# A change to a kernel

A Trainium2 kernel in raw Bass for eight cores. Each change is traced through the code before it is run; then its result is given, and at the end why.

## The inputs

From the reference program:

~~~python
kernel_name = 'mk_recurrent_d1_jaxref_1024_415e88'
~~~

The reference program's inputs, by name, type and shape, before any split over the cores:

~~~text
L0_attn_x: float32 [8, 4096, 1024]
L0_attn_W_qkv: float32 [1024, 3072]
L0_attn_b_qkv: float32 [3072]
L0_attn_ln_w: float32 [1024]
L0_attn_ln_b: float32 [1024]
L0_ffn_wqkv: float32 [2, 1024, 1536]
L0_ffn_q_scale: float32 [2, 64]
L0_ffn_k_scale: float32 [2, 64]
L0_ffn_wo: float32 [2, 512, 1024]
L0_ffn_ln_g: float32 [2, 1024]
L0_ffn_ln_b: float32 [2, 1024]
L0_ffn_w1: float32 [2, 1024, 5460]
L0_ffn_b1: float32 [2, 5460]
L0_ffn_w2: float32 [2, 2730, 1024]
L0_ffn_b2: float32 [2, 1024]
~~~

## The kernel

This version passes the check below. Parts that the changes do not touch are left out, as marked.

~~~python
import numpy as np
import ml_dtypes
import concourse.bass as bass
import concourse.mybir as mybir
from concourse.bass_utils import run_bass_kernel_spmd
from contextlib import ExitStack
F32 = mybir.dt.float32
BF16 = mybir.dt.bfloat16
AF = mybir.ActivationFunctionType
ALU = mybir.AluOpType
AX = mybir.AxisListType
NT = 4096
D = 1024
NKC = 8
WIN = 512
NW = NT // WIN
HEADS = 8
DH = 64
HID = 2730
PAIRS = 22
NTC = 8
NSTEP = 2 * NW
BF = ml_dtypes.bfloat16
def _host_consts():
# ... lines 25 to 27 left out
    half = np.arange(0, DH, 2, dtype=np.float64)
# ... lines 29 to 32 left out
    base = (half + 0.4 * DH) / (1.4 * DH)
    power = (t - NT // 2) / float(WIN // 2)
    scale = base[None, :] ** power[:, None]
    scale = np.concatenate([scale, scale], axis=-1)
# ... lines 37 to 41 left out
    jj = np.arange(128)[:, None]
# ... lines 43 to 45 left out
    past = np.where(jj >= r, 1.0, 0.0)
    fut = np.where(jj <= r, 1.0, 0.0)
    c["mask_pf"] = np.concatenate([past, fut], axis=1).astype(BF)
    c["eps_col"] = np.full((128, 1), 1.0e-5, np.float32)
    return c
# ... lines 51 to 57 stand in the diff
                                                         (128, D)))
    p["bqv_bc"] = rep(bq[2048:3072])
    p["lnw_bc"] = rep(inputs["L0_attn_ln_w"])
    p["lnb_bc"] = rep(inputs["L0_attn_ln_b"])
    wqkv = np.asarray(inputs["L0_ffn_wqkv"], np.float32)
    p["wqkv"] = np.ascontiguousarray(
# ... lines 64 to 125 left out
def fill_edges(n):
    per = [80 // (4 * nch(n))] * (4 * nch(n)) if 0 <= n < NSTEP else []
# ... lines 128 to 130 left out
        e.append(e[-1] + x)
    return e
# ... lines 133 to 143 stand in the diff
    dr = {}
# ... lines 145 to 151 stand in the diff
        ("qk_sc", [128, 2 * 4 * DH], F32), ("cols", [128, NCOLS], F32),
        ("ident_bf", [128, 128], BF16), ("ones_mean", [128, 128], BF16),
        ("tabs", [NW, 128, 4 * 4 * DH], F32),
        ("mask_band", [128, 384], F32), ("mask_pf", [128, 256], BF16),
        ("eps_col", [128, 1], F32),
    ]:
# ... lines 158 to 165 stand in the diff
        return nc.alloc_sbuf_tensor_at(name, shape, dtype, offset=base + off)
    def sem(name):
        return es.enter_context(nc.semaphore(name))
    yl = at("yl", [128, 4, NT], BF16, 0)
    yh = at("yh", [128, 4, NW, WIN + 1], BF16, 32768)
    o = 65600
    ident = at("ident", [128, 128], BF16, o)
    ones_m = at("ones_m", [128, 128], BF16, o + 256)
    mask_pf = at("c_mask_pf", [128, 256], BF16, o + 512)
    eps = at("c_eps", [128, 1], F32, o + 1024)
# ... lines 176 to 180 left out
    p2 = o + 3968
    R2 = p2
    W = [at(f"W{i}", [128, 8, 512], BF16, R2 + 8192 * i) for i in range(2)]
# ... lines 184 to 212 left out
    junk = at("p1junk", [128, D], BF16, o)
    xn_sb = [at(f"p1xn{i}", [128, D], BF16, o + 2048 + 2048 * i) for i in range(4)]
    x_sb = [at(f"p1x{i}", [128, D], F32, o + 10240 + 4096 * i) for i in range(8)]
    st = {nm: at(f"p1{nm}", [128, 32], F32, o + 43008 + 128 * i)
          for i, nm in enumerate(("s1", "s2", "nm", "m2", "var", "nb"))}
    ps2 = ExitStack()
# ... lines 219 to 260 stand in the diff
    d_c1 = [sem(f"d_c1{i}") for i in range(6)]
    d_c2 = [sem(f"d_c2{i}") for i in range(2)]
    d_wo = sem("d_wo")
    d_x = [sem(f"d_x{i}") for i in range(8)]
    p1_sq, p1_s1, p1_var, p1_ex, p1_nb, p1_xn, p1_tr, p1_ev = [
        sem(n) for n in ("p1_sq", "p1_s1", "p1_var", "p1_ex", "p1_nb", "p1_xn", "p1_tr", "p1_ev")]
    d_W = [sem(f"d_W{i}") for i in range(2)]
    d_tab = sem("d_tab")
    d_w1 = [sem(f"d_w1{i}") for i in range(4)]
    d_w2 = [sem(f"d_w2{i}") for i in range(2)]
    (pe_a, pe_t, pe_w1, pe_s, pe_pv, pe_wo, pe_st, pe_w2) = [sem(n) for n in (
        "pe_a", "pe_t", "pe_w1", "pe_s", "pe_pv", "pe_wo", "pe_st", "pe_w2")]
    (a_sq, a_cp, a_v, a_rs, a_ge, a_ex, a_dn, a_ysq, a_ln, a_h2) = [sem(n) for n in (
        "a_sq", "a_cp", "a_v", "a_rs", "a_ge", "a_ex", "a_dn", "a_ysq", "a_ln", "a_h2")]
    (v_ss, v_mx, v_ra, v_qn, v_tr, v_ff, v_mk, v_o, v_y, v_yc, v_ln, v_e, v_f, v_c0) = [
# ... lines 276 to 291 stand in the diff
    def flat(t):
        a = t[:]
        if len(a.shape) == 2:
            return a
        if len(a.shape) == 3:
# ... lines 297 to 306 left out
    def ntok(kc, t0, n):
        return ycur(kc, t0 // WIN, t0 % WIN, n)
# ... lines 309 to 317 left out
    def sp_W(sp, n, r):
# ... lines 319 to 327 left out
        sp.dma_start(out=flat(W[r % 2]), in_=dr["wqks"][n // NW, r]).then_inc(d_W[r % 2], 16)
    def sp_tab(sp, n):
        if n:
            sp.wait_ge(p_t2, n * 16)
        sp.dma_start(out=flat(tab), in_=dr["tabs"][n % NW]).then_inc(d_tab, 16)
    def sp_w1(sp, s, k):
# ... lines 334 to 338 left out
        sp.dma_start(out=flat(w1sl[K % 4]), in_=dr["w1s"][s // NW, k]).then_inc(d_w1[K % 4], 16)
    def sp_w2(sp, s, c):
        C = s * 8 + c
# ... lines 342 to 345 left out
        sp.dma_start(out=flat(w2sl[C % 2]), in_=dr["w2s"][s // NW, c]).then_inc(d_w2[C % 2], 16)
    def sp_prog(sp):
        for it in range(32):
            if it >= 8:
                sp.wait_ge(p1_xn, it - 7)
            sp.dma_start(out=x_sb[it % 8][:], in_=dr["x"][it * 128:(it + 1) * 128, :]
                         ).then_inc(d_x[it % 8], 16)
        sp_W(sp, 0, 0)
# ... lines 354 to 363 stand in the diff
                if s >= 0:
                    for k in range(4, 10):
                        sp_w1(sp, s, k)
# ... lines 367 to 372 stand in the diff
                for c in range(2):
                    sp_w2(sp, s, c)
            if n < NSTEP:
# ... lines 376 to 380 left out
            if n + 1 < NSTEP:
                sp_tab(sp, n + 1)
                sp_W(sp, n + 1, 0)
                sp_W(sp, n + 1, 1)
            if s >= 0:
# ... lines 386 to 425 stand in the diff
        pl.dma_start(out=flat(wo_sb), in_=dr["wo"][l]).then_inc(d_wo, 16)
    def pool_cast(pl, i):
        if i < 3:
            pl.dma_start(out=dr["wqks"][1, i], in_=dr["wqkv"][1, i]).then_inc(d_l1, 16)
        elif i < 9:
            a, b = (i - 3) * 4, min(PAIRS, (i - 2) * 4)
            pl.dma_start(out=dr["w1s"][1, a:b].rearrange("k p f -> (k p) f"),
                         in_=dr["w1"][1, a:b].rearrange("k p f -> (k p) f")).then_inc(d_l1, 16)
        elif i < 11:
            a = (i - 9) * 4
            pl.dma_start(out=dr["w2s"][1, a:a + 4].rearrange("k p f -> (k p) f"),
# ... lines 437 to 445 stand in the diff
        for r in range(3):
            pl.dma_start(out=dr["wqks"][0, r], in_=dr["wqkv"][0, r]).then_inc(d_cq, 16)
        pool_wo(pl, 0)
        for g in range(6):
            a, b = g * 4, min(PAIRS, g * 4 + 4)
            pl.dma_start(out=dr["w1s"][0, a:b].rearrange("k p f -> (k p) f"),
# ... lines 452 to 459 left out
        pl.memset(yh[:, :, 0, 0:1], 0.0).then_inc(ini, 1)
        pl.wait_ge(d_const, NCONST)
        for s in range(-1, NSTEP):
            n = s + 1
            if n >= NSTEP:
                break
# ... lines 466 to 474 stand in the diff
                pl.tensor_tensor(out=tab[:, i], in0=tab[:, i],
                                 in1=qk_sc[:, l, i, :].unsqueeze(1).to_broadcast([128, 4, DH]),
                                 op=ALU.mult).then_inc(p_tab, 1)
            pl.wait_ge(p_tab, 4 * n + 4)
            for i in range(8):
                I = n * 8 + i
                q4 = qc[i % 2][:].rearrange("p (h t c) -> p h t c", t=2, c=32)
# ... lines 482 to 487 left out
                pl.tensor_tensor(out=t1[:].rearrange("p (h d) -> p h d", d=DH),
                                 in0=qc[i % 2][:].rearrange("p (h d) -> p h d", d=DH),
                                 in1=ta.unsqueeze(1).to_broadcast([128, 8, DH]),
                                 op=ALU.mult).then_inc(p_t1, 1)
                for t in range(2):
                    pl.tensor_tensor(out=t4[:, :, t, :], in0=q4[:, :, 1 - t, :],
                                     in1=tb[:, 32 * t:32 * t + 32].unsqueeze(1)
                                     .to_broadcast([128, 8, 32]),
                                     op=ALU.mult).then_inc(p_t2, 1)
            for j, kc in enumerate(LN_POOL):
# ... lines 498 to 501 left out
                if j >= 2:
                    pl.wait_ge(a_h2, n * 8 + LN_ORDER.index(LN_POOL[j - 2]) + 1)
                pl.tensor_tensor(out=e[:], in0=hv(kc, n % NW, 0, 512), in1=rs[:],
                                 op=ALU.mult).then_inc(p_e, 1)
# ... lines 506 to 529 stand in the diff
        if k < 2:
            if s:
                pe.wait_ge(v_yc, s * 8 - 1 if k == 0 else s * 8)
        else:
            pe.wait_ge(v_ff, K - 1)
        for ga in range(2):
            if k == 0 and ga == 1 and s:
                pe.wait_ge(v_yc, s * 8)
            for j, kc in enumerate(LN_ORDER):
                if k == 0 and ga == 0:
                    pe.wait_ge(a_h2, s * 8 + j + 1)
                mm = pe.matmul(out=PS[:, 2 * (k % 2) + ga, :],
                               lhsT=w1sl[K % 4][:, kc, ga * 128:(ga + 1) * 128],
                               rhs=h2n[:, kc, :], start=(j == 0), stop=(j == 7))
            mm.then_inc(pe_w1, 1)
    def pe_unit(pe, n, u):
        r, tt = divmod(u, 4)
# ... lines 547 to 549 left out
        if u == 0:
            pe.wait_ge(a_h2, n * 8)
# ... lines 552 to 557 left out
        for kc in range(NKC):
            mm = pe.matmul(out=PS[:, 4 + u % 3, :], lhsT=hv(kc, w, tt * 128, 128),
                           rhs=W[r % 2][:, kc, :], start=(kc == 0), stop=(kc == NKC - 1))
        mm.then_inc(pe_a, 1)
    def pe_tr(pe, n, i):
# ... lines 563 to 566 left out
        for p in range(4):
            mm = pe.matmul(out=PS[:, 7, p * 128:(p + 1) * 128],
# ... lines 569 to 604 left out
    def pe_fill(pe, s, a, b):
        for m in range(a, b):
            c, fk = divmod(m, PAIRS)
            C = s * 8 + c
# ... lines 609 to 633 left out
        for kc in range(NKC):
# ... lines 635 to 640 left out
    def pe_prog(pe):
        pe.wait_ge(d_const, NCONST)
        for it in range(32):
# ... lines 644 to 646 left out
            for kc in range(NKC):
                mm = pe.matmul(out=PS[:, 2 * (it % 4) + kc // 4, (kc % 4) * 128:(kc % 4) * 128 + 128],
                               lhsT=xn_sb[it % 4][:, kc * 128:(kc + 1) * 128], rhs=ident[:],
                               start=True, stop=True)
            mm.then_inc(p1_tr, 1)
# ... lines 652 to 654 left out
        for s in range(-1, NSTEP):
# ... lines 656 to 686 left out
                pe_fill(pe, s, e[J + 2], e[J + 3])
            pe_stats(pe, n)
# ... lines 689 to 755 stand in the diff
            I = n * 8 + u
            act.wait_ge(pe_a, n * 12 + u + 1)
# ... lines 758 to 761 left out
            act.activation(out=sqb[u % 2][:], in_=S, func=AF.Square).then_inc(a_sq, 1)
# ... lines 763 to 765 left out
        else:
            tt = u - 8
# ... lines 768 to 770 left out
            dst = vt[(n % 2) * 4 + tt][:].rearrange("p g (b d) -> p g b d", d=DH)
# ... lines 772 to 774 left out
    def act_rs(act, n, b):
        B = 2 * n + b
        act.wait_ge(v_mx, B + 1)
        act.activation(out=ss[:, b], in_=ss[:, b], func=AF.Ln).then_inc(a_rs, 1)
        act.wait_ge(a_rs, 2 * B + 1)
        act.activation(out=ss[:, b], in_=ss[:, b], func=AF.Exp, scale=-0.5).then_inc(a_rs, 1)
    def act_pair(act, s, k):
# ... lines 782 to 785 left out
        act.activation(out=gel[k % 2][:], in_=PS[:, 2 * (k % 2), :], func=AF.Gelu,
                       bias=b1_c(s // NW, 0, k)).then_inc(a_ge, 1)
    def act_chunk(act, n, j):
# ... lines 789 to 797 left out
        act.activation(out=pT[(p % 2) * 5 + ci][:, :, a:e], in_=PS[:, b:b + 2, a:e], func=AF.Exp,
                       bias=negm[:, n // NW:n // NW + 1], scale=8.0).then_inc(a_ex, 1)
# ... lines 800 to 812 left out
        for kc in range(NKC):
# ... lines 814 to 824 left out
        for j, kc in enumerate(LN_ORDER):
# ... lines 826 to 837 left out
    def act_prog(act):
        act.wait_ge(d_const, NCONST)
        act.wait_ge(ini, 12)
        act.mul(out=negm[:], in_=negm[:], mul=-8.0).then_inc(ini, 1)
        for g in range(9):
            if g < 8:
                for it in range(4 * g, 4 * g + 4):
# ... lines 845 to 847 left out
                    act.activation(out=junk[:], in_=x_sb[it % 8][:], func=AF.Square,
                                   accum_out=st["s2"][:, it:it + 1]).then_inc(p1_sq, 1)
            if g >= 1:
                act.wait_ge(p1_nb, g)
                for it in range(4 * g - 4, 4 * g):
                    if it >= 4:
                        act.wait_ge(p1_tr, it - 3)
                    act.activation(out=xn_sb[it % 4][:], in_=x_sb[it % 8][:], func=AF.Identity,
                                   scale=st["var"][:, it:it + 1], bias=st["nb"][:, it:it + 1]
                                   ).then_inc(p1_xn, 1)
            if g < 8:
                gs = slice(4 * g, 4 * g + 4)
                act.wait_ge(p1_var, 3 * g + 3)
                act.activation(out=st["var"][:, gs], in_=st["var"][:, gs], func=AF.Ln,
                               bias=eps[:]).then_inc(p1_ex, 1)
                act.wait_ge(p1_ex, 2 * g + 1)
                act.activation(out=st["var"][:, gs], in_=st["var"][:, gs], func=AF.Exp,
                               scale=-0.5).then_inc(p1_ex, 1)
        act.wait_ge(ini, 13)
        for s in range(-1, NSTEP):
# ... lines 868 to 879 left out
            for j in range(4 * N):
                p, ci = divmod(j, N)
                act_chunk(act, n, j)
                if p and ci == N - 1:
                    act_den(act, n, p - 1)
# ... lines 885 to 938 stand in the diff
            dve.wait_ge(pe_w1, 2 * K + 2)
            dve.wait_ge(a_ge, K + 1)
            if k == 0 and s:
                dve.wait_ge(pe_w2, s * 8)
            dve.scalar_tensor_tensor(out=ffn[:, k, :], in0=PS[:, 2 * (k % 2) + 1, :],
                                     scalar=b1_c(s // NW, 1, k), in1=gel[k % 2][:],
                                     op0=ALU.add, op1=ALU.mult).then_inc(v_ff, 1)
# ... lines 946 to 992 left out
        (m0, m1), (c0, c1) = chunks_of(n)[ci][2:4]
# ... lines 994 to 1006 left out
    def dve_yc(dve, s, c):
        l, w = divmod(s, NW)
        C = s * 8 + c
# ... lines 1010 to 1016 left out
        kc = LN_DVE[i]
# ... lines 1018 to 1025 left out
    def dve_prog(dve):
# ... lines 1027 to 1037 left out
        for g in range(9):
# ... lines 1039 to 1045 left out
                dve.tensor_scalar(out=st["nm"][:, gs], in0=st["s1"][:, gs], scalar1=-1.0 / D,
                                  scalar2=0.0, op0=ALU.mult, op1=ALU.add).then_inc(p1_var, 1)
                dve.wait_ge(p1_var, 3 * g + 1)
                dve.tensor_mul(out=st["m2"][:, gs], in0=st["nm"][:, gs], in1=st["nm"][:, gs]
                               ).then_inc(p1_var, 1)
                dve.wait_ge(p1_var, 3 * g + 2)
                dve.wait_ge(p1_sq, 4 * g + 4)
                dve.scalar_tensor_tensor(out=st["var"][:, gs], in0=st["s2"][:, gs],
                                         scalar=1.0 / D, in1=st["m2"][:, gs], op0=ALU.mult,
                                         op1=ALU.subtract).then_inc(p1_var, 1)
            if g >= 1:
                for it in range(4 * g - 4, 4 * g):
                    dve.wait_ge(p1_tr, it + 1)
                    w, t0 = it // 4, (it % 4) * 128
                    for hl in range(2):
                        src = PS[:, 2 * (it % 4) + hl, :].rearrange("p (g t) -> p g t", t=128)
                        dst = (yl[:, :, it * 128:it * 128 + 128] if hl == 0
                               else yh[:, :, w, 1 + t0:1 + t0 + 128])
                        ev = dve.tensor_copy(out=dst, in_=src)
# ... lines 1065 to 1074 left out
        c0 = 1
        for s in range(-1, NSTEP):
# ... lines 1077 to 1088 left out
            for j in range(4 * N):
# ... lines 1090 to 1093 left out
                if s >= 0:
                    for c in groups_done(n, j):
                        dve.wait_ge(v_c0, c0)
# ... lines 1097 to 1101 left out
                    dve_yc(dve, s, c)
            dve_o(dve, n, 3)
            if s >= 0:
# ... lines 1105 to 1111 stand in the diff
                dve.tensor_tensor(out=y, in0=y, in1=PS[:, 2 + c % 2, :], op=ALU.add
                                  ).then_inc(v_y, 1)
            if s >= 0:
# ... lines 1115 to 1130 left out
            if s >= 0 and s % NW < NW - 1:
                dve.wait_ge(p_e, n * 3 + 3)
                dve.wait_ge(pe_st, n * 8 + 8)
                dve.wait_ge(v_yc, s * 8 + 8)
                dve_col0(dve, s % NW)
# ... lines 1136 to 1196 stand in the diff
    block.vector(dve_prog)
    block.gpsimd(pool_prog)
# ... lines 1199 to 1206 left out
def kernel(**inputs):
# ... lines 1208 to 1210 left out
    base = {}
# ... lines 1212 to 1223 left out
~~~

## The check

Each version is built for the chip and then run in the instruction-level simulator with its race detector on. The run must end, and the outputs must be finite and agree with the reference within bounds. A version can fail by a data race, a semaphore race, a deadlock, NaN or inf, wrong values, a read of memory that it has not written, or a refusal by the build. The simulator fills memory that was never written with NaN and refuses most reads of bytes that still belong to an earlier tile.

## Change 1, to the kernel above

~~~diff
--- before.py
+++ after.py
@@ -51,7 +51,9 @@
 def _pack_params(inputs):
     p = {}
     p["x_full"] = np.ascontiguousarray(inputs["L0_attn_x"], dtype=np.float32)
-    p["W_qkv"] = np.ascontiguousarray(inputs["L0_attn_W_qkv"], dtype=np.float32)
+    Wq = np.asarray(inputs["L0_attn_W_qkv"], np.float32)
+    p["W_qkv"] = np.ascontiguousarray(
+        Wq.reshape(8, 128, 3, D).transpose(2, 1, 0, 3).reshape(3, 128, 8 * D))
     bq = np.asarray(inputs["L0_attn_b_qkv"], dtype=np.float32)
     p["bqkv_cols"] = np.ascontiguousarray(bq[0:2048].reshape(16, 128).T)
     rep = lambda a: np.ascontiguousarray(np.broadcast_to(np.asarray(a, np.float32).reshape(1, D),
@@ -133,11 +135,20 @@
 def groups_done(n, pos):
     e = fill_edges(n)
     return [c for c in range(8) if e[pos] < 22 * (c + 1) <= e[pos + 1]]
-def nbands(tc):
-    return max(0, tc * 4 - 2)
-def bands(tc):
-    jjs = [j for j in range(tc * 4 - 2, tc * 4 + 2) if 0 <= j < 32]
-    return jjs + ([30, 31] if tc == NTC - 1 else [])
+PV_AT = {}
+S_AT = {}
+for _tc in range(NTC):
+    _tiles = [j for j in range(_tc * 4 - 2, _tc * 4 + 2) if j >= 0] + ([30, 31] if _tc == 7 else [])
+    for _i, _j in enumerate(_tiles):
+        S_AT[_tc * 24 + 17 + _i] = _j
+        PV_AT[(_tc + 1) * 24 + 1 + 4 * _i] = _j
+NG = 9 * 24 + 12
+def last_s(it):
+    g = [G for G, j in PV_AT.items() if j == it][0] + 1
+    return max([j + 1 for G, j in S_AT.items() if G < g])
+def t_before(jj):
+    g = [G for G, j in S_AT.items() if j == jj][0]
+    return max([j + 1 for G, j in PV_AT.items() if G + 1 <= g] + [0])
 def build_program():
     nc = bass.Bass("TRN2", target_bir_lowering=False)
     es = ExitStack()
@@ -145,7 +156,7 @@
     dr["x"] = nc.dram_tensor("x", [NT, D], F32, kind="ExternalInput").ap()
     dr["out"] = nc.dram_tensor("out", [NT, D], F32, kind="ExternalOutput").ap()
     for nm, shp, dt in [
-        ("W_qkv", [D, 3 * D], F32), ("bqkv_cols", [128, 16], F32),
+        ("W_qkv", [3, 128, 8 * D], F32), ("bqkv_cols", [128, 16], F32),
         ("bqv_bc", [128, D], F32), ("lnw_bc", [128, D], F32), ("lnb_bc", [128, D], F32),
         ("wqkv", [2, 3, 128, 4096], F32), ("wo", [2, 128, 4096], F32),
         ("w1", [2, PAIRS, 128, 2048], F32), ("w2", [2, 8, 128, PAIRS * 128], F32),
@@ -158,8 +169,8 @@
         dr[nm] = nc.dram_tensor(nm, shp, dt, kind="ExternalInput").ap()
     dr["w1s"] = nc.dram_tensor("w1s", [2, PAIRS, 128, 2048], BF16, kind="Internal").ap()
     dr["w2s"] = nc.dram_tensor("w2s", [2, 8, 128, PAIRS * 128], BF16, kind="Internal").ap()
-    dr["wqs"] = nc.dram_tensor("wqs", [D, 3 * D], BF16, kind="Internal").ap()
-    dr["xnTd"] = nc.dram_tensor("xnTd", [NKC, 128, NT], BF16, kind="Internal").ap()
+    dr["wqs"] = nc.dram_tensor("wqs", [3, 128, 8 * D], BF16, kind="Internal").ap()
+    dr["xnTd"] = nc.dram_tensor("xnTd", [NTC, 128, NKC, 512], BF16, kind="Internal").ap()
     dr["wqks"] = nc.dram_tensor("wqks", [2, 3, 128, 4096], BF16, kind="Internal").ap()
     base = -(-nc.sbuf_base // 32) * 32
     def at(name, shape, dtype, off):
@@ -219,42 +230,28 @@
     PS = ps2.enter_context(nc.psum_tensor("ps", [128, 8, 512], F32))
     ps2.close()
     ps3s = ExitStack()
-    ps3 = [ps3s.enter_context(nc.psum_tensor(f"ps3_{i}", [128, 512], F32)) for i in range(7)]
-    ps_tb3 = ps3s.enter_context(nc.psum_tensor("ps_tb3", [128, 1024], BF16))
+    for i in range(7):
+        ps3s.enter_context(nc.psum_tensor(f"ps_low{i}", [128, 512], F32))
+    T16 = ps3s.enter_context(nc.psum_tensor("ps_t16", [128, 1024], BF16))
     ps3s.close()
-    p3o = [p2]
-    def sb3(name, shape, dtype):
-        t = at(name, shape, dtype, p3o[0])
-        n = 4 if dtype == F32 else 2
-        for d in shape[1:]:
-            n *= d
-        p3o[0] += -(-n // 32) * 32
-        return t
-    lnw_bc = sb3("lnw_b", [128, 1024], F32)
-    lnb_bc = sb3("lnb_b", [128, 1024], F32)
-    bv_bc = sb3("bv_b", [128, 1024], F32)
-    mask_band = sb3("c_mask_band", [128, 384], F32)
-    bqkv_cols = sb3("c_bqkv_cols", [128, 16], F32)
-    x2_sb = [sb3(f"p3x2_{i}", [128, D], F32) for i in range(4)]
-    junk3 = sb3("p3junk", [128, D], BF16)
-    xnT2 = [[sb3(f"p3xnT{par}_{kc}", [128, 512], BF16) for kc in range(NKC)]
-            for par in range(2)]
-    qT3 = [sb3(f"p3qT{kc}", [128, 768], BF16) for kc in range(NKC)]
-    kT3 = [sb3(f"p3kT{kc}", [128, 768], BF16) for kc in range(NKC)]
-    v3 = [sb3(f"p3v{s}", [128, 1024], BF16) for s in range(8)]
-    wslab = [sb3(f"p3ws{i}", [128, 512], BF16) for i in range(8)]
-    vslab = [sb3(f"p3vs{i}", [128, 1024], BF16) for i in range(3)]
-    sT3 = [sb3(f"p3sT{i}", [128, 384], BF16) for i in range(4)]
-    s_nat = [sb3(f"p3sn{i}", [128, 1024], BF16) for i in range(2)]
-    t_half = sb3("p3th", [128, 512], BF16)
-    tmp3 = sb3("p3tmp", [128, 512], BF16)
-    g_sb = sb3("p3g", [128, 1024], BF16)
-    sg_sb = sb3("p3sg", [128, 1024], BF16)
-    out_sb = [sb3(f"p3out{i}", [128, D], F32) for i in range(2)]
-    osq = [sb3(f"osq{i}", [128, 1], F32) for i in range(2)]
-    orow = {nm: sb3(f"p3o{nm}", [128, 1], F32)
-            for nm in ("s1", "s1b", "mean", "m2", "var")}
-    assert base + p3o[0] <= nc.sbuf_usable_end
+    W3 = at("W3", [128, 3, NKC, D], BF16, R2)
+    xnT = [at(f"xnT{i}", [128, NKC, 512], BF16, R2 + 49152 + 8192 * i) for i in range(2)]
+    qT3 = at("qT3", [128, NKC, 768], BF16, R2 + 65536)
+    assert R2 + 77824 == o
+    kT3 = at("kT3", [128, NKC, 768], BF16, o)
+    v3 = [at(f"v3_{i}", [128, D], BF16, o + 12288 + 2048 * i) for i in range(8)]
+    sT3 = [at(f"sT3_{i}", [128, 384], BF16, o + 28672 + 768 * i) for i in range(6)]
+    lnw_bc = at("lnw_b", [128, D], F32, o + 33280)
+    lnb_bc = at("lnb_b", [128, D], F32, o + 37376)
+    bv_bc = at("bv_b", [128, D], F32, o + 41472)
+    x2 = [at(f"x2_{i}", [128, D], F32, o + 45568 + 4096 * i) for i in range(3)]
+    sn = [at(f"sn{i}", [128, D], BF16, o + 57856 + 2048 * i) for i in range(2)]
+    g_sb = at("g_sb", [128, D], BF16, o + 61952)
+    ost = {nm: [at(f"o{nm}{i}", [128, 1], F32, o + 64000 + 64 * i2 + 32 * i) for i in range(2)]
+           for i2, nm in enumerate(("s1", "s2", "mean", "m2", "var"))}
+    assert base + o + 64320 <= nc.sbuf_usable_end
+    mask_band = at("c_mask_band", [128, 384], F32, 65600 + 1664)
+    bqkv_cols = at("c_bqkv_cols", [128, 16], F32, 65600 + 3712)
     d_const, ini, d_spill, d_l1, d_wqs = [
         sem(n) for n in ("d_const", "ini", "d_spill", "d_l1", "d_wqs")]
     d_cq = sem("d_cq")
@@ -276,16 +273,15 @@
         sem(n) for n in ("v_ss", "v_mx", "v_ra", "v_qn", "v_tr", "v_ff", "v_mk", "v_o", "v_y",
                          "v_yc", "v_ln", "v_e", "v_f", "v_c0")]
     (p_tab, p_t1, p_t2, p_e, p_f) = [sem(n) for n in ("p_tab", "p_t1", "p_t2", "p_e", "p_f")]
-    d_row3 = sem("d_row3")
+    d_row3, d_mb = sem("d_row3"), sem("d_mb")
+    d_W3 = [sem(f"d_W3{i}") for i in range(3)]
     d_xn3 = [sem(f"d_xn3{i}") for i in range(2)]
-    d_x2 = [sem(f"d_x2{i}") for i in range(4)]
-    d_ws = [sem(f"d_ws{i}") for i in range(8)]
-    d_v3 = [sem(f"d_v3{i}") for i in range(3)]
-    d_out = [sem(f"d_out{i}") for i in range(2)]
-    (pe_q3, a_q3, pe_v3, v_v3, pe_bs, v_sT, pe_o3, a_os, ln_o, v_th, p_m3, p_a3,
-     pe_tb, a_si, v_sg, v_out) = [sem(n) for n in (
-         "pe_q3", "a_q3", "pe_v3", "v_v3", "pe_bs", "v_sT", "pe_o3", "a_os", "ln_o",
-         "v_th", "p_m3", "p_a3", "pe_tb", "a_si", "v_sg", "v_out")]
+    d_x2 = [sem(f"d_x2{i}") for i in range(3)]
+    d_out = [sem(f"d_out{i}") for i in range(3)]
+    (pe_q3, a_q3, v_v3, pe_bs, v_sT, pe_o3, v_s1, a_s2, v_st, a_st, v_sn, p_m3, p_a3,
+     pe_tb, a_si, v_out) = [sem(n) for n in (
+         "pe_q3", "a_q3", "v_v3", "pe_bs", "v_sT", "pe_o3", "v_s1", "a_s2", "v_st", "a_st",
+         "v_sn", "p_m3", "p_a3", "pe_tb", "a_si", "v_out")]
     CONSTS = [(ident, "ident_bf"), (ones_m, "ones_mean"), (mask_pf, "mask_pf"),
               (eps, "eps_col"), (cols, "cols"), (qk_sc, "qk_sc")]
     NCONST = 16 * len(CONSTS)
@@ -354,10 +350,11 @@
         sp_W(sp, 0, 1)
         sp_tab(sp, 0)
         sp.wait_ge(p1_ev, 32)
-        for kc in range(4):
-            sp.dma_start(out=dr["xnTd"][kc], in_=yl[:, kc, :]).then_inc(d_spill, 16)
-            sp.dma_start(out=dr["xnTd"][4 + kc].rearrange("p (w t) -> p w t", w=NW),
-                         in_=yh[:, kc, :, 1:WIN + 1]).then_inc(d_spill, 16)
+        for w in range(NW):
+            sp.dma_start(out=dr["xnTd"][w, :, 0:4, :], in_=yl[:, :, w * WIN:(w + 1) * WIN]
+                         ).then_inc(d_spill, 16)
+            sp.dma_start(out=dr["xnTd"][w, :, 4:8, :], in_=yh[:, :, w, 1:WIN + 1]
+                         ).then_inc(d_spill, 16)
         for s in range(-1, NSTEP):
             n = s + 1
             if n < NSTEP:
@@ -367,6 +364,19 @@
                 sp_W(sp, n, 2)
                 if n == NW:
                     sp.wait_ge(d_l1, 16 * 11)
+            else:
+                sp.wait_ge(a_h2, NSTEP * 8)
+                sp.wait_ge(d_spill, 256)
+                sp.wait_ge(d_wqs, 48)
+                sp.dma_start(out=W3[:, 0].rearrange("p k f -> p (k f)"), in_=dr["wqs"][0]
+                             ).then_inc(d_W3[0], 16)
+                for i in range(2):
+                    sp.dma_start(out=xnT[i][:], in_=dr["xnTd"][i]).then_inc(d_xn3[i], 16)
+                sp.dma_start(out=mask_band[:], in_=dr["mask_band"]).then_inc(d_mb, 16)
+                sp.dma_start(out=bqkv_cols[:], in_=dr["bqkv_cols"]).then_inc(d_mb, 16)
+                for r in range(1, 3):
+                    sp.dma_start(out=W3[:, r].rearrange("p k f -> p (k f)"), in_=dr["wqs"][r]
+                                 ).then_inc(d_W3[r], 16)
             if s >= 0:
                 for k in range(10 if n < NSTEP else 4, PAIRS):
                     sp_w1(sp, s, k)
@@ -386,40 +396,29 @@
                 for c in range(6, 8):
                     sp_w2(sp, s, c)
         sp.wait_ge(v_yc, 128)
-        sp.wait_ge(d_wqs, 128)
-        sp.wait_ge(d_row3, 80)
-        for kc in range(1, NKC, 2):
-            sp.dma_start(out=xnT2[0][kc][:], in_=dr["xnTd"][kc, :, 0:512]
-                         ).then_inc(d_xn3[0], 16)
-        for tc in range(NTC):
-            for g in range(4):
-                for kc in range(NKC):
-                    n = tc * 32 + g * 8 + kc
-                    if n >= 8:
-                        sp.wait_ge(pe_q3, n - 7)
-                    sp.dma_start(out=wslab[kc][:],
-                                 in_=dr["wqs"][kc * 128:(kc + 1) * 128, g * 512:(g + 1) * 512]
-                                 ).then_inc(d_ws[kc], 16)
-            for n in range(tc * 16, tc * 16 + 16):
-                if n >= 3:
-                    sp.wait_ge(pe_v3, n - 2)
-                kc = n % 8
-                sp.dma_start(out=vslab[n % 3][:],
-                             in_=dr["wqs"][kc * 128:(kc + 1) * 128, 2048:3072]
-                             ).then_inc(d_v3[n % 3], 16)
-            if tc + 1 < NTC:
-                if tc >= 1:
-                    sp.wait_ge(pe_v3, tc * 16)
-                for kc in range(1, NKC, 2):
-                    sp.dma_start(out=xnT2[(tc + 1) % 2][kc][:],
-                                 in_=dr["xnTd"][kc, :, (tc + 1) * 512:(tc + 2) * 512]
-                                 ).then_inc(d_xn3[(tc + 1) % 2], 16)
-            for it in bands(tc):
-                sp.wait_ge(v_out, it + 1)
-                sp.dma_start(out=dr["out"][it * 128:(it + 1) * 128, :], in_=out_sb[it % 2][:]
-                             ).then_inc(d_out[it % 2], 16)
-        sp.wait_ge(d_out[0], 16 * 16)
-        sp.wait_ge(d_out[1], 16 * 16)
+        for t, nm in [(bv_bc, "bqv_bc"), (lnw_bc, "lnw_bc"), (lnb_bc, "lnb_bc")]:
+            sp.dma_start(out=t[:], in_=dr[nm]).then_inc(d_row3, 16)
+        for it in range(3):
+            sp.dma_start(out=x2[it][:], in_=dr["x"][it * 128:(it + 1) * 128, :]
+                         ).then_inc(d_x2[it], 16)
+        for G in range(NG):
+            tc, g = divmod(G, 24)
+            if g == 4 and 1 <= tc < NTC - 1:
+                sp.wait_ge(pe_q3, tc * 24)
+                sp.dma_start(out=xnT[(tc + 1) % 2][:], in_=dr["xnTd"][tc + 1]
+                             ).then_inc(d_xn3[(tc + 1) % 2], 16)
+            it = PV_AT.get(G - 9)
+            if it is not None:
+                sp.wait_ge(v_out, 2 * it + 2)
+                sp.dma_start(out=dr["out"][it * 128:(it + 1) * 128, :], in_=x2[it % 3][:]
+                             ).then_inc(d_out[it % 3], 16)
+            it = PV_AT.get(G - 12)
+            if it is not None and it + 3 < 32:
+                sp.wait_ge(d_out[it % 3], 16 * (it // 3 + 1))
+                sp.dma_start(out=x2[it % 3][:], in_=dr["x"][(it + 3) * 128:(it + 4) * 128, :]
+                             ).then_inc(d_x2[it % 3], 16)
+        for i in range(3):
+            sp.wait_ge(d_out[i], 16 * len(range(i, 32, 3)))
     def pool_wo(pl, l):
         if l:
             pl.wait_ge(pe_wo, 64)
@@ -437,9 +436,7 @@
                          in_=dr["w2"][1, a:a + 4].rearrange("k p f -> (k p) f")
                          ).then_inc(d_l1, 16)
         else:
-            kc = i - 11
-            pl.dma_start(out=dr["wqs"][kc * 128:(kc + 1) * 128, :],
-                         in_=dr["W_qkv"][kc * 128:(kc + 1) * 128, :]).then_inc(d_wqs, 16)
+            pl.dma_start(out=dr["wqs"][i - 11], in_=dr["W_qkv"][i - 11]).then_inc(d_wqs, 16)
     def pool_prog(pl):
         for t, nm in CONSTS:
             pl.dma_start(out=flat(t), in_=dr[nm]).then_inc(d_const, 16)
@@ -466,9 +463,9 @@
             l = n // NW
             if n == NW:
                 pool_wo(pl, 1)
-            if 1 <= n <= 10:
+            if 1 <= n <= 7:
                 pool_cast(pl, 2 * n - 2)
-                if 2 * n - 1 < 19:
+                if 2 * n - 1 < 14:
                     pool_cast(pl, 2 * n - 1)
             pl.wait_ge(d_tab, 16 * (n + 1))
             for i in range(4):
@@ -506,24 +503,14 @@
                 pl.wait_ge(p_e, J + 1)
                 pl.tensor_tensor(out=e[:], in0=e[:], in1=nb[:], op=ALU.subtract
                                  ).then_inc(p_f, 1)
-        pl.wait_ge(v_yc, 128)
-        for t, nm in [(lnw_bc, "lnw_bc"), (lnb_bc, "lnb_bc"), (bv_bc, "bqv_bc"),
-                      (mask_band, "mask_band"), (bqkv_cols, "bqkv_cols")]:
-            pl.dma_start(out=t[:], in_=dr[nm]).then_inc(d_row3, 16)
-        pl.wait_ge(d_row3, 80)
+        pl.wait_ge(d_row3, 48)
         for it in range(32):
-            for half in range(2):
-                n = it * 2 + half
-                hs = slice(half * 512, (half + 1) * 512)
-                pl.wait_ge(v_th, n + 1)
-                if n:
-                    pl.wait_ge(p_a3, n)
-                pl.tensor_mul(out=tmp3[:], in0=t_half[:], in1=lnw_bc[:, hs]).then_inc(p_m3, 1)
-                pl.wait_ge(p_m3, n + 1)
-                if it >= 2:
-                    pl.wait_ge(v_sg, it - 1)
-                pl.tensor_add(out=s_nat[it % 2][:, hs], in0=tmp3[:], in1=lnb_bc[:, hs]
-                              ).then_inc(p_a3, 1)
+            pl.wait_ge(v_sn, it + 1)
+            pl.tensor_tensor(out=sn[it % 2][:], in0=sn[it % 2][:], in1=lnw_bc[:], op=ALU.mult
+                             ).then_inc(p_m3, 1)
+            pl.wait_ge(p_m3, it + 1)
+            pl.tensor_tensor(out=sn[it % 2][:], in0=sn[it % 2][:], in1=lnb_bc[:], op=ALU.add
+                             ).then_inc(p_a3, 1)
     def pe_pair(pe, s, k):
         K = s * PAIRS + k
         pe.wait_ge(d_w1[K % 4], 16 * (K // 4 + 1))
@@ -689,67 +676,77 @@
             if s >= 0:
                 pe_fill(pe, s, e[J + 3], e[J + 4])
         pe.wait_ge(v_yc, 128)
-        pe.wait_ge(d_row3, 80)
-        for tc in range(NTC):
-            xnT = xnT2[tc % 2]
-            pe.wait_ge(d_xn3[tc % 2], 128 * (tc // 2 + 1))
-            for g in range(4):
-                if g == 0 and tc:
-                    pe.wait_ge(v_v3, tc * 8)
-                if g:
-                    pe.wait_ge(a_q3, (tc * 4 + g) * 16)
+        for G in range(NG):
+            tc, g = divmod(G, 24)
+            if tc < NTC:
+                pe_proj(pe, tc, g)
+            if G in PV_AT:
+                pe_pv3(pe, PV_AT[G])
+            if G - 1 in PV_AT:
+                pe_t3(pe, PV_AT[G - 1])
+            if G in S_AT:
+                pe_s3(pe, S_AT[G])
+    def pe_proj(pe, tc, g):
+        r, m = divmod(g, 8)
+        n = tc * 24 + g
+        if m == 0 and tc == 0:
+            pe.wait_ge(d_W3[r], 16)
+        if g == 0:
+            pe.wait_ge(d_xn3[tc % 2], 16 * (tc // 2 + 1))
+        if n >= 3:
+            tcp, gp = divmod(n - 3, 24)
+            if gp < 16:
+                pe.wait_ge(a_q3, tcp * 16 + gp + 1)
+            else:
+                pe.wait_ge(v_v3, tcp * 8 + gp - 15)
+        for kc in range(NKC):
+            if r < 2:
+                mm = pe.matmul(out=PS[:, n % 3, :], lhsT=W3[:, r, kc, m * 128:(m + 1) * 128],
+                               rhs=xnT[tc % 2][:, kc, :], start=(kc == 0), stop=(kc == NKC - 1))
+            else:
+                mm = pe.matmul(out=PS[:, n % 3, :],
+                               lhsT=xnT[tc % 2][:, kc, (m // 2) * 128:(m // 2) * 128 + 128],
+                               rhs=W3[:, 2, kc, (m % 2) * 512:(m % 2) * 512 + 512],
+                               start=(kc == 0), stop=(kc == NKC - 1))
+        mm.then_inc(pe_q3, 1)
+    def pe_s3(pe, jj):
+        nb3 = min(3, 32 - jj)
+        b0 = jj % 6
+        first = min(nb3, 6 - b0)
+        pe.wait_ge(a_q3, 16 * (min(jj + 2, 31) // 4 + 1))
+        if jj:
+            pe.wait_ge(v_sT, jj)
+        if t_before(jj):
+            pe.wait_ge(a_si, t_before(jj))
+        for c0, c1, q0 in ((0, first, b0), (first, nb3, 0)):
+            if c0 < c1:
                 for kc in range(NKC):
-                    pe.wait_ge(d_ws[kc], 16 * (tc * 4 + g + 1))
-                    for mi in range(4):
-                        mm = pe.matmul(out=ps3[mi][:], lhsT=wslab[kc][:, mi * 128:(mi + 1) * 128],
-                                       rhs=xnT[kc][:], start=(kc == 0), stop=(kc == NKC - 1))
-                    mm.then_inc(pe_q3, 1)
-            for wv in range(2):
-                if wv == 0:
-                    pe.wait_ge(a_q3, (tc * 4 + 4) * 16)
-                else:
-                    pe.wait_ge(v_v3, tc * 8 + 4)
-                for kc in range(NKC):
-                    n = tc * 16 + wv * 8 + kc
-                    pe.wait_ge(d_v3[n % 3], 16 * (n // 3 + 1))
-                    for tt in (wv * 2, wv * 2 + 1):
-                        for half in range(2):
-                            mm = pe.matmul(out=ps3[(tt % 2) * 2 + half][:],
-                                           lhsT=xnT[kc][:, tt * 128:(tt + 1) * 128],
-                                           rhs=vslab[n % 3][:, half * 512:(half + 1) * 512],
-                                           start=(kc == 0), stop=(kc == NKC - 1))
-                    mm.then_inc(pe_v3, 1)
-            for jj in bands(tc):
-                W = min(384, NT - jj * 128)
-                if jj:
-                    pe.wait_ge(v_sT, jj)
-                for bi in range((W + 127) // 128):
-                    ib = jj + bi
-                    for kc in range(NKC):
-                        mm = pe.matmul(out=ps3[4][:, bi * 128:bi * 128 + 128],
-                                       lhsT=kT3[kc][:, (jj % 6) * 128:(jj % 6) * 128 + 128],
-                                       rhs=qT3[kc][:, (ib % 6) * 128:(ib % 6) * 128 + 128],
-                                       start=(kc == 0), stop=(kc == NKC - 1))
-                mm.then_inc(pe_bs, 1)
-                if jj:
-                    pe.wait_ge(v_th, jj * 2)
-                pe.wait_ge(v_sT, jj + 1)
-                pe.wait_ge(v_v3, tc * 8 + 8)
-                jts = [j for j in range(jj - 2, jj + 1) if j >= 0]
-                for half in range(2):
-                    for i, j2 in enumerate(jts):
-                        off = (jj - j2) * 128
-                        mm = pe.matmul(out=ps3[5 + half][:], lhsT=sT3[j2 % 4][:, off:off + 128],
-                                       rhs=v3[j2 % 8][:, half * 512:(half + 1) * 512],
-                                       start=(i == 0), stop=(i == len(jts) - 1))
-                mm.then_inc(pe_o3, 1)
-                if jj:
-                    pe.wait_ge(a_si, jj)
-                for kc in range(NKC):
-                    tr = pe.transpose(out=ps_tb3[:, kc * 128:(kc + 1) * 128],
-                                      in_=ntok(kc, jj * 128, 128),
-                                      identity=ident[:])
-                tr.then_inc(pe_tb, 1)
+                    mm = pe.matmul(out=PS[:, 7, c0 * 128:c1 * 128],
+                                   lhsT=kT3[:, kc, b0 * 128:b0 * 128 + 128],
+                                   rhs=qT3[:, kc, q0 * 128:(q0 + c1 - c0) * 128],
+                                   start=(kc == 0), stop=(kc == NKC - 1))
+        mm.then_inc(pe_bs, 1)
+    def pe_pv3(pe, it):
+        jts = [j for j in range(it - 2, it + 1) if j >= 0]
+        pe.wait_ge(v_sT, it + 1)
+        pe.wait_ge(v_v3, 2 * it + 2)
+        if it >= 2:
+            pe.wait_ge(v_sn, it - 1)
+        for half in range(2):
+            for i, j in enumerate(jts):
+                mm = pe.matmul(out=PS[:, 3 + 2 * (it % 2) + half, :],
+                               lhsT=sT3[j % 6][:, (it - j) * 128:(it - j) * 128 + 128],
+                               rhs=v3[j % 8][:, half * 512:(half + 1) * 512],
+                               start=(i == 0), stop=(i == len(jts) - 1))
+        mm.then_inc(pe_o3, 1)
+    def pe_t3(pe, it):
+        if it:
+            pe.wait_ge(a_si, it)
+        pe.wait_ge(v_sT, last_s(it))
+        for kc in range(NKC):
+            tr = pe.transpose(out=T16[:, kc * 128:(kc + 1) * 128], in_=ntok(kc, it * 128, 128),
+                              identity=ident[:])
+        tr.then_inc(pe_tb, 1)
     def act_unit(act, n, u):
         S = PS[:, 4 + u % 3, :]
         if u < 8:
@@ -885,54 +882,47 @@
             act_den(act, n, 3)
             act_ln(act, n)
         act.wait_ge(v_yc, 128)
-        act.wait_ge(d_row3, 80)
-        for kc in range(0, NKC, 2):
-            act.dma_start(out=xnT2[0][kc][:], in_=dr["xnTd"][kc, :, 0:512]).then_inc(d_xn3[0], 16)
-        for tc in range(NTC):
-            for g in range(4):
-                act.wait_ge(pe_q3, tc * 32 + g * 8 + 8)
-                if nbands(tc) and g == 0:
-                    act.wait_ge(pe_bs, nbands(tc))
-                for mi in range(4):
-                    m = g * 4 + mi
-                    dst = qT3[m] if m < 8 else kT3[m - 8]
-                    for q4 in range(4):
-                        cb = (tc * 4 + q4) % 6
-                        act.activation(out=dst[:, cb * 128:(cb + 1) * 128],
-                                       in_=ps3[mi][:, q4 * 128:(q4 + 1) * 128],
-                                       func=AF.Identity, bias=bqkv_cols[:, m:m + 1]
-                                       ).then_inc(a_q3, 1)
-            if tc + 1 < NTC:
-                act.wait_ge(pe_v3, max(1, tc) * 16)
-                for kc in range(0, NKC, 2):
-                    act.dma_start(out=xnT2[(tc + 1) % 2][kc][:],
-                                  in_=dr["xnTd"][kc, :, (tc + 1) * 512:(tc + 2) * 512]
-                                  ).then_inc(d_xn3[(tc + 1) % 2], 16)
-            for it in bands(tc):
-                if it >= 4:
-                    act.wait_ge(v_out, it - 3)
-                act.dma_start(out=x2_sb[it % 4][:], in_=dr["x"][it * 128:(it + 1) * 128, :]
-                              ).then_inc(d_x2[it % 4], 16)
-                act.wait_ge(pe_o3, it + 1)
-                if it:
-                    act.wait_ge(ln_o, 9 * (it - 1) + 4)
-                for half in range(2):
-                    if it * 2 + half:
-                        act.wait_ge(a_os, it * 2 + half)
-                    act.activation(out=junk3[:, 0:512], in_=ps3[5 + half][:], func=AF.Square,
-                                   accum_out=osq[half][:]).then_inc(a_os, 1)
-                act.wait_ge(ln_o, 9 * it + 4)
-                act.mul(out=orow["mean"][:], in_=orow["s1"][:], mul=1.0 / D).then_inc(ln_o, 1)
-                act.wait_ge(ln_o, 9 * it + 5)
-                act.activation(out=orow["m2"][:], in_=orow["mean"][:], func=AF.Square
-                               ).then_inc(ln_o, 1)
-                act.wait_ge(ln_o, 9 * it + 7)
-                act.activation(out=orow["var"][:], in_=orow["var"][:], func=AF.Sqrt,
-                               bias=eps[:]).then_inc(ln_o, 1)
+        act.wait_ge(d_mb, 32)
+        for G in range(NG):
+            tc, g = divmod(G, 24)
+            if tc < NTC and g < 16:
+                act_q3(act, tc, g)
+            if G - 2 in PV_AT:
+                it = PV_AT[G - 2]
+                act.wait_ge(v_s1, it + 1)
+                if it >= 2:
+                    act.wait_ge(v_out, 2 * it - 3)
+                act.activation(out=sn[it % 2][:].rearrange("p (h f) -> p h f", h=2),
+                               in_=PS[:, 3 + 2 * (it % 2):5 + 2 * (it % 2), :], func=AF.Square,
+                               accum_out=ost["s2"][it % 2][:]).then_inc(a_s2, 1)
+            if G - 3 in PV_AT:
+                it = PV_AT[G - 3]
                 act.wait_ge(pe_tb, it + 1)
                 if it:
-                    act.wait_ge(v_sg, it)
-                act.activation(out=g_sb[:], in_=ps_tb3[:], func=AF.Silu).then_inc(a_si, 1)
+                    act.wait_ge(v_out, 2 * it - 1)
+                act.activation(out=g_sb[:], in_=T16[:], func=AF.Silu).then_inc(a_si, 1)
+            if G - 4 in PV_AT:
+                it = PV_AT[G - 4]
+                var = ost["var"][it % 2]
+                act.wait_ge(v_st, 3 * it + 3)
+                act.activation(out=var[:], in_=var[:], func=AF.Ln, bias=eps[:]).then_inc(a_st, 1)
+                act.wait_ge(a_st, 2 * it + 1)
+                act.activation(out=var[:], in_=var[:], func=AF.Exp, scale=-0.5).then_inc(a_st, 1)
+    def act_q3(act, tc, g):
+        n = tc * 24 + g
+        r, m = divmod(g, 8)
+        b0 = (tc * 4) % 6
+        dst = qT3 if r == 0 else kT3
+        act.wait_ge(pe_q3, n + 1)
+        if g == 0 and tc:
+            act.wait_ge(pe_bs, tc * 4 - 2)
+        first = min(4, 6 - b0)
+        for c0, c1, q0 in ((0, first, b0), (first, 4, 0)):
+            if c0 < c1:
+                ev = act.activation(out=dst[:, m, q0 * 128:(q0 + c1 - c0) * 128],
+                                    in_=PS[:, n % 3, c0 * 128:c1 * 128], func=AF.Identity,
+                                    bias=bqkv_cols[:, g:g + 1])
+        ev.then_inc(a_q3, 1)
     def dve_slot(dve, s, n, k):
         if s >= 0:
             K = s * PAIRS + k
@@ -1105,7 +1095,7 @@
                 for c in groups_done(n, J + 1):
                     dve_yc(dve, s, c)
             if n == 0:
-                dve.wait_ge(d_spill, 128)
+                dve.wait_ge(d_spill, 256)
             for c in range(NKC):
                 y = ycur(c, n % NW, 0, 512)
                 dve.wait_ge(pe_wo, n * 8 + c + 1)
@@ -1136,61 +1126,69 @@
                 c0 += 1
                 dve.wait_ge(v_c0, c0)
         dve.wait_ge(v_yc, 128)
-        dve.wait_ge(d_row3, 80)
-        for tc in range(NTC):
-            for wv in range(2):
-                dve.wait_ge(pe_v3, tc * 16 + wv * 8 + 8)
-                if nbands(tc):
-                    dve.wait_ge(pe_o3, nbands(tc))
-                for tt in (wv * 2, wv * 2 + 1):
-                    for half in range(2):
-                        hs = slice(half * 512, (half + 1) * 512)
-                        dve.tensor_add(out=v3[(tc * 4 + tt) % 8][:, hs],
-                                       in0=ps3[(tt % 2) * 2 + half][:], in1=bv_bc[:, hs]
-                                       ).then_inc(v_v3, 1)
-            for it in bands(tc):
-                W = min(384, NT - it * 128)
-                dve.wait_ge(pe_bs, it + 1)
+        dve.wait_ge(d_mb, 32)
+        dve.wait_ge(d_row3, 48)
+        for G in range(NG):
+            tc, g = divmod(G, 24)
+            if tc < NTC and g >= 16:
+                m = g - 16
+                n = tc * 24 + g
+                tile = tc * 4 + m // 2
+                dve.wait_ge(pe_q3, n + 1)
+                if tile >= 8:
+                    dve.wait_ge(pe_o3, tile - 5)
+                hs = slice((m % 2) * 512, (m % 2) * 512 + 512)
+                dve.tensor_tensor(out=v3[tile % 8][:, hs], in0=PS[:, n % 3, :], in1=bv_bc[:, hs],
+                                  op=ALU.add).then_inc(v_v3, 1)
+            if G in S_AT:
+                jj = S_AT[G]
+                wd = min(384, NT - jj * 128)
+                dve.wait_ge(pe_bs, jj + 1)
+                if jj >= 6:
+                    dve.wait_ge(pe_o3, jj - 3)
+                dve.tensor_tensor(out=sT3[jj % 6][:, 0:wd], in0=PS[:, 7, 0:wd],
+                                  in1=mask_band[:, 0:wd], op=ALU.mult).then_inc(v_sT, 1)
+            if G - 1 in PV_AT:
+                it = PV_AT[G - 1]
+                i = it % 2
+                dve.wait_ge(pe_o3, it + 1)
                 if it >= 2:
-                    dve.wait_ge(pe_o3, it - 1)
-                dve.tensor_mul(out=sT3[it % 4][:, 0:W], in0=ps3[4][:, 0:W],
-                               in1=mask_band[:, 0:W]).then_inc(v_sT, 1)
-                base = 9 * it
-                dve.wait_ge(a_os, 2 * it + 2)
-                if it:
-                    dve.wait_ge(ln_o, base)
-                dve.reduce_sum(out=orow["s1"][:], in_=ps3[5][:], axis=AX.X).then_inc(ln_o, 1)
-                dve.reduce_sum(out=orow["s1b"][:], in_=ps3[6][:], axis=AX.X).then_inc(ln_o, 1)
-                dve.wait_ge(ln_o, base + 2)
-                dve.tensor_add(out=orow["s1"][:], in0=orow["s1"][:], in1=orow["s1b"][:]
-                               ).then_inc(ln_o, 1)
-                dve.wait_ge(ln_o, base + 3)
-                dve.tensor_add(out=orow["s1b"][:], in0=osq[0][:], in1=osq[1][:]).then_inc(ln_o, 1)
-                dve.wait_ge(ln_o, base + 6)
-                dve.scalar_tensor_tensor(out=orow["var"][:], in0=orow["s1b"][:], scalar=1.0 / D,
-                                         in1=orow["m2"][:], op0=ALU.mult, op1=ALU.subtract
-                                         ).then_inc(ln_o, 1)
-                dve.wait_ge(ln_o, base + 8)
-                dve.reciprocal(out=orow["var"][:], in_=orow["var"][:]).then_inc(ln_o, 1)
-                dve.wait_ge(ln_o, base + 9)
-                for half in range(2):
-                    n = it * 2 + half
-                    if n:
-                        dve.wait_ge(p_m3, n)
-                    dve.tensor_scalar(out=t_half[:], in0=ps3[5 + half][:],
-                                      scalar1=orow["mean"][:], scalar2=orow["var"][:],
-                                      op0=ALU.subtract, op1=ALU.mult).then_inc(v_th, 1)
-                dve.wait_ge(p_a3, 2 * it + 2)
+                    dve.wait_ge(v_sn, it - 1)
+                dve.reduce_sum(out=ost["s1"][i][:], in_=PS[:, 3 + 2 * i:5 + 2 * i, :], axis=AX.XY
+                               ).then_inc(v_s1, 1)
+                dve.wait_ge(v_s1, it + 1)
+                dve.tensor_scalar(out=ost["mean"][i][:], in0=ost["s1"][i][:], scalar1=1.0 / D,
+                                  scalar2=0.0, op0=ALU.mult, op1=ALU.add).then_inc(v_st, 1)
+                dve.wait_ge(v_st, 3 * it + 1)
+                dve.tensor_mul(out=ost["m2"][i][:], in0=ost["mean"][i][:], in1=ost["mean"][i][:]
+                               ).then_inc(v_st, 1)
+            if G - 3 in PV_AT:
+                it = PV_AT[G - 3]
+                i = it % 2
+                dve.wait_ge(a_s2, it + 1)
+                dve.wait_ge(v_st, 3 * it + 2)
+                dve.scalar_tensor_tensor(out=ost["var"][i][:], in0=ost["s2"][i][:],
+                                         scalar=1.0 / D, in1=ost["m2"][i][:], op0=ALU.mult,
+                                         op1=ALU.subtract).then_inc(v_st, 1)
+            if G - 5 in PV_AT:
+                it = PV_AT[G - 5]
+                i = it % 2
+                dve.wait_ge(a_st, 2 * it + 2)
+                dve.tensor_scalar(out=sn[i][:].rearrange("p (h f) -> p h f", h=2),
+                                  in0=PS[:, 3 + 2 * i:5 + 2 * i, :],
+                                  scalar1=ost["mean"][i][:], scalar2=ost["var"][i][:],
+                                  op0=ALU.subtract, op1=ALU.mult).then_inc(v_sn, 1)
+            if G - 9 in PV_AT:
+                it = PV_AT[G - 9]
+                i = it % 2
+                dve.wait_ge(p_a3, it + 1)
                 dve.wait_ge(a_si, it + 1)
-                if it:
-                    dve.wait_ge(v_out, it)
-                dve.tensor_mul(out=sg_sb[:], in0=s_nat[it % 2][:], in1=g_sb[:]).then_inc(v_sg, 1)
-                dve.wait_ge(v_sg, it + 1)
-                dve.wait_ge(d_x2[it % 4], 16 * (it // 4 + 1))
-                if it >= 2:
-                    dve.wait_ge(d_out[it % 2], 16 * (it // 2))
-                dve.tensor_add(out=out_sb[it % 2][:], in0=x2_sb[it % 4][:], in1=sg_sb[:]
-                               ).then_inc(v_out, 1)
+                dve.tensor_tensor(out=sn[i][:], in0=sn[i][:], in1=g_sb[:], op=ALU.mult
+                                  ).then_inc(v_out, 1)
+                dve.wait_ge(v_out, 2 * it + 1)
+                dve.wait_ge(d_x2[it % 3], 16 * (it // 3 + 1))
+                dve.tensor_tensor(out=x2[it % 3][:], in0=x2[it % 3][:], in1=sn[i][:], op=ALU.add
+                                  ).then_inc(v_out, 1)
     block = es.enter_context(nc.Block())
     block.tensor(pe_prog)
     block.scalar(act_prog)
~~~

### Trace

1. The diff, in order.
 - Host: `W_qkv` is repacked as [3,128,8*D], indexed r, p, (kc, d).
 - `PV_AT`, `S_AT`, `NG`, `last_s`, `t_before` replace `bands`/`nbands`.
 - DRAM: `wqs` is [3,128,8192], `xnTd` is [NTC,128,NKC,512].
 - PSUM: phase 3 uses `PS` banks 0-6, with `T16` (bf16) beside `PS[:, 7]`.
 - SBUF: `W3`, `xnT`, `qT3` in R2; `kT3`, `v3`, `sT3`, row constants, `x2`, `sn`, `g_sb`, `ost` above; `mask_band`, `bqkv_cols` in the constant area.
 - Semaphores: new `d_mb`, `d_W3`, three `d_x2`/`d_out`, `v_s1`, `a_s2`, `v_st`, `a_st`, `v_sn`; removed `ln_o`, `v_th`, `v_sg`, `pe_v3`, `a_os`.
 - SP: 16 spills, early `W3`/`xnT`/mask loads, then a G loop.
 - Pool: 14 casts; a per-tile multiply and add on `sn`.
 - PE: `pe_proj`, `pe_pv3`, `pe_t3`, `pe_s3`. ACT: `act_q3`, Square, Silu, Ln/Exp. DVE: one G loop; its spill wait becomes 256.

2. Schedule tables. tc=0 gives tiles 0,1: `S_AT[17]=0`, `S_AT[18]=1`, `PV_AT[25]=0`, `PV_AT[29]=1`. tc=1 gives tiles 2..5 with S at 41..44 and PV at 49,53,57,61. tc=7 gives 26..31 with S at 185..190 and PV at 193..213. NG is 228, and the last offset, 213+12=225, fits. Neighbouring PV positions inside a chunk are exactly 4 apart.

3. Layouts. `Wq.reshape(8,128,3,D).transpose(2,1,0,3)` gives [r, p, kc, d], which matches `W3[:, r, kc, ...]`. The spill `xnTd[w, :, 0:4, :]` takes [128,4,512] from `yl`, and the `yh` half takes the same shape. There are 8*2 spills of 16, so 256, which both waits use. Casts 11, 12, 13 are issued for n=6 and 7 and give `d_wqs` 48; casts 0..10 give `d_l1` 176. These counts agree.

4. Do the early loads at s=15 overwrite live bytes? They follow `sp.wait_ge(a_h2, NSTEP * 8)`, the end of the last normalisation. The exact buffers in R2 and at 65600+1664 are declared in left-out lines, so overlap with buffers still in use cannot be checked there. The wait itself is reachable: `a_h2` 128 needs only loads issued in earlier steps.

5. Projection banks. Unit n uses bank n%3 and waits for the evacuation of unit n-3: `a_q3` tcp*16+gp+1, or `v_v3` tcp*8+gp-15 (gp=16 gives 1). `act_q3` increments once per unit, on its last piece. For n=3 the wait is `a_q3` 1; for n=24 it is unit 21, `v_v3` 6. Correct.

6. Bank 7 is shared by S and T. `pe_t3` waits `v_sT` for every S issued before it (`last_s(0)`=2), and `pe_s3` waits `a_si` for every T before it (`t_before(2)`: T at 26 and 30, so 2). The second `start` inside `pe_s3` clears bits of a bank whose first group is finished; the Trainium skill (PSUM) states that bits and not data are cleared. Closed.

7. xnT ring: tc+1 is loaded at g==4 of tc (1..6) after `pe_q3` tc*24, so the reader of the same slot, tc-1, is finished. q/k ring: tc overwrites tiles 4tc-6..4tc-3 after `pe_bs` tc*4-2. The remaining tiles start at 4tc-2. Closed.

8. Now the per-tile chain across ACT and DVE. Each tile makes two `v_out` increments: number 2*it+1 after the multiply by `g_sb`, and 2*it+2 after the add into `x2`. Silu of tile X guards `g_sb` by `act.wait_ge(v_out, 2 * it - 1)`, which is number 2(X-1)+1, the multiply of tile X-1. Is that multiply reachable on DVE by then? Run X=1.
 - ACT, G=27: Square of tile 0. G=28: Silu of tile 0, no `v_out` wait. G=29: Ln/Exp of tile 0, `a_st`=2. G=31: Square of tile 1, guarded only by `v_s1` 2 since it<2.
 - ACT, G=32: `PV_AT[29]`=1, so Silu of tile 1 waits `pe_tb` 2 and `v_out` 1.
 - ACT, G=33: Ln/Exp of tile 1 would bring `a_st` to 3 and 4.

9. DVE for the same trips.
 - G=26: reduce of tile 0. G=28: var of tile 0. G=30: reduce of tile 1, and `sn` of tile 0 after `a_st` 2. G=32: var of tile 1 after `a_s2` 2, which ACT supplied at its G=31.
 - G=34: two blocks apply. `G - 5` is 29, tile 1, and stands first: `dve.wait_ge(a_st, 2 * it + 2)`, which is 4. Only after it stands the `G - 9` block, 34-9=25, tile 0, whose multiply makes `v_out` 1.

10. Does anything else supply either count? `a_st` is incremented only by the two ACT instructions of the `G - 4` block, so 4 needs ACT past G=32. `v_out` is incremented only in DVE's `G - 9` block; the first increment belongs to tile 0 at G=34. ACT at G=32 holds for `v_out` 1; DVE at G=34 holds for `a_st` 4. The skill pages give each engine its own instruction stream with in-order ACT and DVE queues, so neither wait can be passed over. This is a closed cycle that timing cannot avoid, and it recurs for every pair of tiles 4 apart.

11. Remaining place: Square of tile it writes `sn[it % 2]` after `v_out` 2*it-3, the multiply of it-2, while the following add still reads `sn`. That looks unguarded, since the reduce of tile it stands before the add on DVE. It first applies to it=2 (PV 49, ACT G=51), beyond the point where ACT has stopped at G=32. It cannot be met first.

12. Weighing. The projection, rings and bank 7 hold, and the `sn` overlap comes later than the stop. The cycle between Silu of tile 1 and the `G - 5` block of tile 1 is certain on every schedule, early in the last phase. The forecast is that the run never ends: ACT waits for `v_out` 1 and DVE for `a_st` 4.

Verdict before the run: it deadlocks (chance of passing: 3 in 100).

### Result

The version deadlocked.

~~~text
DeadlockException: Deadlock detected!
simulate(): machine quiescent with 5 timeline(s) still parked — deadlock:
  Core 0: DVE waits for ACT, ACT waits for DVE.
  Core 0: DVE is stuck at I-28568 (EventSemaphore, just before kernel.py:1177): a_st (Sem199) is 2 and must be >= 4. ACT I-23296 (Activation, kernel.py:908) would add 1, but comes 6 instructions after I-23290, where ACT is stuck; 61 more instructions would add to it.
  Core 0: ACT is stuck at I-23290 (EventSemaphore, just before kernel.py:903): v_out (Sem205) is 0 and must be >= 1. DVE I-28572 (TensorTensor, kernel.py:1186) would add 1, but comes 4 instructions after I-28568, where DVE is stuck; 63 more instructions would add to it.
  Core 0: SP is stuck at I-31706 (EventSemaphore, just before kernel.py:413): v_out (Sem205) is 0 and must be >= 2. DVE I-28572 (TensorTensor, kernel.py:1186) would add 1, but comes 4 instructions after I-28568, where DVE is stuck; 63 more instructions would add to it.
  Core 0: PE is stuck at I-16706 (EventSemaphore, just before kernel.py:704): a_q3 (Sem191) is 25 and must be >= 26. ACT I-23294 (Activation, kernel.py:922) would add 1, but comes 4 instructions after I-23290, where ACT is stuck; 102 more instructions would add to it.
  Core 0: PL is stuck at I-30330 (EventSemaphore, just before kernel.py:509): v_sn (Sem200) is 1 and must be >= 2. DVE I-28569 (TensorScalarPtr, kernel.py:1177) would add 1, but comes 1 instruction after I-28568, where DVE is stuck; 30 more instructions would add to it.
~~~

## Trying a fix

Step 10 found this cycle: DVE needs a_st 4 (it is 2) while ACT needs v_out 1 (it is 0). The multiply must precede the next tile's `G - 5` block and also the S block at G=65. Step 11's Square guard and the S slots of tiles 30 and 31 are mended too.

~~~diff
--- before.py
+++ after.py
@@ -141,5 +141,5 @@
     _tiles = [j for j in range(_tc * 4 - 2, _tc * 4 + 2) if j >= 0] + ([30, 31] if _tc == 7 else [])
     for _i, _j in enumerate(_tiles):
-        S_AT[_tc * 24 + 17 + _i] = _j
+        S_AT[_tc * 24 + (17 + _i if _i < 4 else 9 + 4 * _i)] = _j
         PV_AT[(_tc + 1) * 24 + 1 + 4 * _i] = _j
 NG = 9 * 24 + 12
@@ -892,5 +892,5 @@
                 act.wait_ge(v_s1, it + 1)
                 if it >= 2:
-                    act.wait_ge(v_out, 2 * it - 3)
+                    act.wait_ge(v_out, 2 * it - 2)
                 act.activation(out=sn[it % 2][:].rearrange("p (h f) -> p h f", h=2),
                                in_=PS[:, 3 + 2 * (it % 2):5 + 2 * (it % 2), :], func=AF.Square,
@@ -1179,6 +1179,6 @@
                                   scalar1=ost["mean"][i][:], scalar2=ost["var"][i][:],
                                   op0=ALU.subtract, op1=ALU.mult).then_inc(v_sn, 1)
-            if G - 9 in PV_AT:
-                it = PV_AT[G - 9]
+            if G - 7 in PV_AT:
+                it = PV_AT[G - 7]
                 i = it % 2
                 dve.wait_ge(p_a3, it + 1)
~~~

Tile 0 multiplies at G=32, before `sn` of tile 1. Tile 4 multiplies at G=64, before S at 65 needs `a_si` 6. S of 30 and 31 move to G=193 and 197, where PV of 26 and 27 can supply `pe_o3` 27 and 28; at 189 that wait would hold forever. `2 * it - 2` covers the add reading `sn`. The counts close; an overlap resting on left-out declarations or a numeric miss remains possible. Chance of passing: 83 in 100.

The patched version passed the check.

The run confirms the three hunks together; none was run alone, and the patched version was not run on a chip. The patch cures the fault: the multiply stands before the waits that closed the cycle. It gives up two slots of slack for Pool's multiply and add. "must precede" holds only while `g_sb` is one buffer; a second one, 2048 bytes more, is another place to mend, and the printed lines do not show whether it fits.

## Why change 1 failed

A wait may name only work that can be reached without anything the waiter issues after it. One buffer allows that as long as its consumer stands, on its own engine, before any wait that needs, directly or through another engine, what the producer issues after its own wait.

Before the change Silu waited for `v_sg` at `it`, the multiply of tile it-1. DVE had issued that multiply in the trip for tile it-1, before any wait in the trip for tile `it`. The skewed slots took that order away.

The rule comes from the code's program order and the skill page's separate in-order engine streams, so a chip would hang too.

The trace in hindsight. The forecast was right, by the right cause. Steps 8 to 10 decided it, and their counts match the message. Three other steps fall short.

Step 12 says that the rings hold, but no step traced the `sT3` ring. At G=190 PE waits in `pe_s3` of tile 31 for `v_sT` 31, which DVE makes only after its wait at G=189. PE never gets to G=193, where the PV of tile 26 would release DVE. The failing run stopped long before this second cycle. The patched version moves both S slots.

Step 6 checked that bank 7 is not overwritten, but not that its waits can be met. `pe_s3` of tile 6, at G=65, needs Silu of tile 5, which needs the multiply of tile 4. In the failing version that multiply stood at DVE's G=66, behind the S block that waits for `pe_s3`.

Step 11's doubt was real in the code, but it opens first at tile 4, where the reduce stands before the add of tile 2 in DVE's G=58. At tile 2 the add of tile 0 (G=34) precedes the reduce (G=50). No run shows that overlap failing.

Step 4 left open whether the early loads overlap live buffers. The patched version passes with those loads unchanged.

To carry over. When a pipeline is skewed over engines by fixed slot offsets, compare each single buffer's lifetime with the spacing of the tiles. A producer's wait for the previous consumer closes a cycle if that consumer stands, on its engine, behind a wait for something the producer issues later. Where the spacing changes, as in the last chunk, count the slots again.
